# A change to a kernel

A Trainium2 kernel in Tile for eight cores. Each change is traced through the code before it is run; then its result is given, and at the end why.

## The reference

~~~python
import numpy as np
import jax
import jax.numpy as jnp
def _softmax(x, axis=-1):
    return jax.nn.softmax(x, axis=axis)
def _gelu(x):
    return jax.nn.gelu(x, approximate=True)
def _silu(x):
    return jax.nn.silu(x)
def _sigmoid(x):
    return jax.nn.sigmoid(x)
def _layernorm(x, axis=-1, eps=1e-05):
    m = jnp.mean(x, axis=axis, keepdims=True)
    v = jnp.var(x, axis=axis, keepdims=True)
    return (x - m) / jnp.sqrt(v + eps)
def _scatter_add(tgt, idx, src, axis=0):
    return tgt.at[idx].add(src)
def _segment_sum(src, seg, n):
    return jax.ops.segment_sum(src, seg, n)
kernel_name = 'mk_xattn_ffn_d1_seqx_r4_f2c84f'
def setup_float32(seed: int=0):
    np.random.seed(seed)
    _w = jnp.asarray
    def _rec_inputs():
        import jax
        import jax.numpy as jnp
        _rk = jax.random.key(0)
        x = 7.22e-05 + 1 * jax.random.normal(jax.random.fold_in(_rk, 1), (1, 2048, 256), jnp.float32)
        _lenS = 2048 - jax.random.randint(jax.random.fold_in(_rk, 7), (1,), 0, max(1, 2048 // 4) + 1, jnp.int32)
        _lenS2 = 1601 - jax.random.randint(jax.random.fold_in(_rk, 8), (1,), 0, max(1, 1601 // 4) + 1, jnp.int32)
        _ctx_768P = jax.random.normal(jax.random.fold_in(_rk, 11), (1, 16, 192), jnp.float32)
        _ctx_768c = jax.random.dirichlet(jax.random.fold_in(_rk, 511), 0.3 * jnp.ones((16,), jnp.float32), (1, 1601))
        _ctx_768t = jnp.einsum('bsk,bkd->bsd', _ctx_768c, _ctx_768P)
        _ctx_768t = _ctx_768t * jax.lax.rsqrt(jnp.mean(jnp.square(_ctx_768t)) + 1e-12) * 0.953939
        ctx_768 = 2.09791e-05 + 1.00001 * (_ctx_768t + 0.3 * jax.random.normal(jax.random.fold_in(_rk, 611), (1, 1601, 192), jnp.float32))
        return (x, ctx_768)
    x, ctx_768 = _rec_inputs()
    def _L0_xattn_setup():
        import jax, jax.numpy as jnp
        import numpy as np
        HEADS = 16
        DIM_HEAD = 64
        key = jax.random.key(0)
        ks = jax.random.split(key, 7)
        B, Nq, Dq = (4, 512, 256)
        Nk, Dc = (256, 192)
        inner = HEADS * DIM_HEAD
        sq = 1.0 / np.sqrt(Dq)
        sc = 1.0 / np.sqrt(Dc)
        si = 1.0 / np.sqrt(inner)
        return {'x': jax.random.normal(ks[0], (B, Nq, Dq), dtype=jnp.float32), 'context': jax.random.normal(ks[1], (B, Nk, Dc), dtype=jnp.float32), 'Wq': jax.random.normal(ks[2], (Dq, inner), dtype=jnp.float32) * sq, 'Wk': jax.random.normal(ks[3], (Dc, inner), dtype=jnp.float32) * sc, 'Wv': jax.random.normal(ks[4], (Dc, inner), dtype=jnp.float32) * sc, 'Wo': jax.random.normal(ks[5], (inner, Dq), dtype=jnp.float32) * si, 'bo': jax.random.normal(ks[6], (Dq,), dtype=jnp.float32) * 0.01}
    _L0_xattn_all = _L0_xattn_setup()
    _L0_xattn_in = {k: v for k, v in _L0_xattn_all.items() if k in ('Wq', 'Wk', 'Wv', 'Wo', 'bo')}
    del _L0_xattn_all
    def _L0_ffn_setup():
        import jax, jax.numpy as jnp
        import numpy as np
        DIM = 256
        NUM_EXPERTS = 8
        HIDDEN = 1024
        CAP_FACTOR = 2.0
        B, S = (4, 512)
        key = jax.random.key(0)
        ks = jax.random.split(key, 6)
        scale_r = 1.0 / np.sqrt(DIM)
        scale_1 = 1.0 / np.sqrt(DIM)
        scale_2 = 1.0 / np.sqrt(HIDDEN)
        return {'x': jax.random.normal(ks[0], (B, S, DIM), dtype=jnp.float32), 'router_w': jax.random.uniform(ks[1], (NUM_EXPERTS, DIM), jnp.float32, -scale_r, scale_r), 'w1': jax.random.uniform(ks[2], (NUM_EXPERTS, DIM, HIDDEN), jnp.float32, -scale_1, scale_1), 'b1': jax.random.uniform(ks[3], (NUM_EXPERTS, HIDDEN), jnp.float32, -scale_1, scale_1), 'w2': jax.random.uniform(ks[4], (NUM_EXPERTS, HIDDEN, DIM), jnp.float32, -scale_2, scale_2), 'b2': jax.random.uniform(ks[5], (NUM_EXPERTS, DIM), jnp.float32, -scale_2, scale_2)}
    _L0_ffn_all = _L0_ffn_setup()
    _L0_ffn_in = {k: v for k, v in _L0_ffn_all.items() if k in ('router_w', 'w1', 'b1', 'w2', 'b2')}
    del _L0_ffn_all
    return {'x': x, 'ctx_768': ctx_768, 'L0_xattn_Wq': _L0_xattn_in['Wq'], 'L0_xattn_Wk': _L0_xattn_in['Wk'], 'L0_xattn_Wv': _L0_xattn_in['Wv'], 'L0_xattn_Wo': _L0_xattn_in['Wo'], 'L0_xattn_bo': _L0_xattn_in['bo'], 'L0_ffn_router_w': _L0_ffn_in['router_w'], 'L0_ffn_w1': _L0_ffn_in['w1'], 'L0_ffn_b1': _L0_ffn_in['b1'], 'L0_ffn_w2': _L0_ffn_in['w2'], 'L0_ffn_b2': _L0_ffn_in['b2']}
def reference_float32(x, ctx_768, L0_xattn_Wq, L0_xattn_Wk, L0_xattn_Wv, L0_xattn_Wo, L0_xattn_bo, L0_ffn_router_w, L0_ffn_w1, L0_ffn_b1, L0_ffn_w2, L0_ffn_b2):
    import jax
    import jax.numpy as jnp
    def _L0_xattn_ref(x, context, Wq, Wk, Wv, Wo, bo):
        import jax, jax.numpy as jnp
        import numpy as np
        HEADS = 16
        DIM_HEAD = 64
        B, Nq, _ = x.shape
        Nk = context.shape[1]
        h, dh = (HEADS, DIM_HEAD)
        q = (x @ Wq).reshape(B, Nq, h, dh)
        k = (context @ Wk).reshape(B, Nk, h, dh)
        v = (context @ Wv).reshape(B, Nk, h, dh)
        scale = 1.0 / jnp.sqrt(jnp.asarray(dh, dtype=x.dtype))
        scores = jnp.einsum('bqhd,bkhd->bhqk', q, k) * scale
        attn = jax.nn.softmax(scores, axis=-1)
        out = jnp.einsum('bhqk,bkhd->bqhd', attn, v).reshape(B, Nq, h * dh)
        return out @ Wo + bo
    def _L0_ffn_ref(x, router_w, w1, b1, w2, b2):
        import jax, jax.numpy as jnp
        import numpy as np
        DIM = 256
        NUM_EXPERTS = 8
        HIDDEN = 1024
        CAP_FACTOR = 2.0
        B, S = (4, 512)
        Bz, Sz, Dz = x.shape
        E = router_w.shape[0]
        capacity = max(1, int(Sz * CAP_FACTOR / E) + 1)
        scores = jax.nn.softmax(jnp.einsum('bsd,ed->bse', x, router_w), axis=-1)
        scores_t = jnp.swapaxes(scores, 1, 2)
        gate_vals, sel_idx = jax.lax.top_k(scores_t, capacity)
        b_idx = jnp.arange(Bz)[:, None, None]
        tokens = x[b_idx, sel_idx]
        h = jnp.einsum('becd,edh->bech', tokens, w1) + b1[None, :, None, :]
        h = jax.nn.gelu(h, approximate=False)
        y = jnp.einsum('bech,ehd->becd', h, w2) + b2[None, :, None, :]
        gated = y * gate_vals[..., None]
        out = jnp.zeros_like(x).at[b_idx, sel_idx].add(gated)
        return out
    x = x + _L0_xattn_ref(_layernorm(x, axis=-1), ctx_768, L0_xattn_Wq, L0_xattn_Wk, L0_xattn_Wv, L0_xattn_Wo, L0_xattn_bo)
    x = x + _L0_ffn_ref(_layernorm(x, axis=-1), L0_ffn_router_w, L0_ffn_w1, L0_ffn_b1, L0_ffn_w2, L0_ffn_b2)
    return x
_drawn_inputs = setup_float32
def setup_float32(seed=0):
    import zlib
    import numpy as np
    out = dict(_drawn_inputs(seed))
    spreads = {}
    factors = {'L0_xattn_bo': 6.099, 'L0_ffn_b1': 8.0, 'L0_ffn_b2': 8.0}
    for name, (base, spread) in spreads.items():
        noise = np.random.default_rng([zlib.crc32(name.encode()), seed]).standard_normal(out[name].shape)
        drawn = base * np.exp(spread * noise) if base else spread * noise
        out[name] = jnp.asarray(drawn.astype(out[name].dtype))
    for name, factor in factors.items():
        out[name] = (out[name] * factor).astype(out[name].dtype)
    return out
def setup_inputs():
    return {k: jnp.asarray(v).astype(jnp.bfloat16) for k, v in setup_float32(0).items()}
def reference(**inputs):
    out = reference_float32(**{k: v.astype(jnp.float32) for k, v in inputs.items()})
    return jax.tree.map(lambda v: v.astype(jnp.bfloat16), out)
~~~

## The kernel

This version passes the check below.

~~~python
from concourse import mybir
import concourse.bass as bass
from concourse.masks import make_identity
F32 = mybir.dt.float32
BF = mybir.dt.bfloat16
I32 = mybir.dt.int32
AF = mybir.ActivationFunctionType
ALU = mybir.AluOpType
AX = mybir.AxisListType
SEQ, D, NK, DC = 2048, 256, 1601, 192
NE, HID = 8, 1024
CAP = 513
NKT = 13
GROUPS = [list(range(8))]
W8 = ("core_a", "core_b", "hbm")
def input_shard_spec():
    return {
        "L0_xattn_Wq": (None, W8),
        "L0_xattn_Wk": (None, W8),
        "L0_xattn_Wv": (None, W8),
    }
def kernel(tc, ins, outs):
    nc = tc.nc
    x = ins["x"].rearrange("b s d -> (b s) d")
    ctx = ins["ctx_768"].rearrange("b s d -> (b s) d")
    out = outs[0].rearrange("b s d -> (b s) d")
    with tc.sbuf_pool(name="const", bufs=1) as cp, \
            tc.sbuf_pool(name="work", bufs=2) as wp, \
            tc.sbuf_pool(name="pp", bufs=10) as ppool, \
            tc.psum_pool(name="ps_s", bufs=2) as ps_s, \
            tc.psum_pool(name="ps_o", bufs=1) as ps_o, \
            tc.psum_pool(name="ps_m", bufs=2) as ps_m:
        xin = cp.tile([128, 4, D], BF, name="xin")
        cin = cp.tile([128, NKT, DC], BF, name="cin")
        cv = ctx[0:1536, :].rearrange("(p n) d -> p n d", n=12)
        wq = cp.tile([128, 2, 128], BF, name="wq")
        wk = cp.tile([96, 2, 128], BF, name="wk")
        wv = cp.tile([96, 2, 128], BF, name="wv")
        for g in range(2):
            nc.sync.dma_start(out=xin[:, 2 * g:2 * g + 2, :], in_=x[256 * g:256 * g + 256, :].rearrange("(n p) d -> p n d", p=128))
        nc.scalar.dma_start(out=cin[:, 0:4, :], in_=cv[:, 0:4, :])
        nc.scalar.dma_start(out=wk[:], in_=ins["L0_xattn_Wk"].rearrange("(k p) m -> p k m", p=96))
        nc.sync.dma_start(out=wq[:], in_=ins["L0_xattn_Wq"].rearrange("(k p) m -> p k m", p=128))
        nc.scalar.dma_start(out=wv[:], in_=ins["L0_xattn_Wv"].rearrange("(k p) m -> p k m", p=96))
        pid_sp = nc.sync.partition_id()
        xo = cp.tile([128, 2, D], BF, name="xo")
        nc.sync.dma_start(out=cin[:, 4:12, :], in_=cv[:, 4:12, :])
        nc.sync.dma_start(out=xo[:], in_=x.rearrange("(h t) d -> t h d", h=2)[bass.ds(pid_sp * 128, 128), :, :])
        nc.sync.dma_start(out=cin[0:65, 12, :], in_=ctx[1536:1601, :])
        bo = cp.tile([128, D], BF, name="bo")
        nc.sync.dma_start(out=bo[:], in_=ins["L0_xattn_bo"][:].partition_broadcast(128))
        rw = cp.tile([8, D], BF, name="rw")
        nc.sync.dma_start(out=rw[:], in_=ins["L0_ffn_router_w"][:, :])
        b1r = cp.tile([64, 128], BF, name="b1r")
        nc.sync.dma_start(out=b1r[:], in_=ins["L0_ffn_b1"].rearrange("e (j p) -> (e j) p", p=128))
        b2 = cp.tile([8, D], BF, name="b2")
        nc.sync.dma_start(out=b2[:], in_=ins["L0_ffn_b2"][:, :])
        wo = cp.tile([128, 8, D], BF, name="wo")
        nc.sync.dma_start(out=wo[:], in_=ins["L0_xattn_Wo"].rearrange("(r p) d -> p r d", p=128))
        w1 = cp.tile([128, NE, 2, HID], BF, name="w1")
        w2 = cp.tile([128, NE, 8, D], BF, name="w2")
        wz = cp.tile([128, 512], BF, name="wz")
        nc.vector.memset(wz[:], 0.0)
        ident = cp.tile([128, 128], BF, name="ident")
        make_identity(nc, ident[:])
        ones = cp.tile([128, 128], BF, name="ones")
        nc.vector.memset(ones[:], 1.0)
        ebase = cp.tile([128, 1], F32, name="ebase")
        nc.vector.memset(ebase[:], 2.718281828459045)
        mhalf = cp.tile([128, 1], F32, name="mhalf")
        nc.vector.memset(mhalf[:], -0.5)
        hones = cp.tile([128, 2], BF, name="hones")
        nc.vector.memset(hones[:], 0.0)
        nc.vector.memset(hones[0:64, 0:1], 1.0)
        nc.vector.memset(hones[64:128, 1:2], 1.0)
        msk = cp.tile([128, 128], BF, name="msk")
        nc.gpsimd.memset(msk[:], 0.0)
        for hd in range(2):
            m3 = msk[:, hd * 64:hd * 64 + 64]
            for c in range(4):
                nc.gpsimd.affine_select(out=m3, in_=m3, compare_op=ALU.not_equal, fill=1.0, base=-(32 * c + hd),
                                        pattern=[[0, 64]], channel_multiplier=1)
        hsel = msk[:].rearrange("p (a b) -> p a b", a=2)[:, :, 0]
        kTt = cp.tile([128, 128], BF, name="kTt")
        nc.gpsimd.memset(kTt[:], 0.0)
        kx = cp.tile([128, 32], BF, name="kx")
        nc.gpsimd.memset(kx[:], 0.0)
        def load_weights():
            nc.gpsimd.memset(w1[:, 0, 0, 0:1], 0.0)
            for e in range(NE):
                nc.sync.dma_start(out=w1[:, e], in_=ins["L0_ffn_w1"][e].rearrange("(k p) m -> p k m", p=128))
        def load_w2():
            nc.gpsimd.memset(w2[:, 0, 0, 0:1], 0.0)
            for e in range(NE):
                nc.sync.dma_start(out=w2[:, e], in_=ins["L0_ffn_w2"][e].rearrange("(k p) m -> p k m", p=128))
        def layernorm(tiles, outs_, tag):
            ln_apply(ln_stats(tiles, tag), tiles, outs_, tag)
        def ln_stats(tiles, tag):
            n = len(tiles)
            st = wp.tile([128, n, 6], F32, name=tag + "st")
            mv = wp.tile([128, n, 2], F32, name=tag + "mv")
            for i, t in enumerate(tiles):
                nc.vector.bn_stats(st[:, i, :], t)
            for i, t in enumerate(tiles):
                nc.vector.bn_aggr(mv[:, i, :], st[:, i, :])
            return mv
        def ln_rstd(mv, n, tag):
            ve = wp.tile([128, n], F32, name=tag + "ve")
            nc.vector.tensor_scalar(ve[:], mv[:, :, 1], 1e-5, None, op0=ALU.add)
            r = wp.tile([128, n], F32, name=tag + "r")
            nc.gpsimd.tensor_tensor(r[:], ve[:], mhalf[:].to_broadcast([128, n]), op=ALU.pow)
            return r
        def ln_apply(mv, tiles, outs_, tag, r=None):
            r = ln_rstd(mv, len(tiles), tag) if r is None else r
            for i, (t, o) in enumerate(zip(tiles, outs_)):
                nc.vector.tensor_scalar(o, t, mv[:, i, 0:1], r[:, i:i + 1], op0=ALU.subtract, op1=ALU.mult)
        cT = cp.tile([96, 2, NK], BF, name="cT")
        kT = cp.tile([128, 1536], BF, name="kT")
        v = cp.tile([128, 12, 128], BF, name="v")
        vt = cp.tile([128, 64], BF, name="vt")
        vx = cp.tile([128, 128], BF, name="vx")
        QT = cp.tile([128, SEQ], BF, name="QT")
        y1 = cp.tile([128, 4, D], BF, name="y1")
        yT = cp.tile([128, 2, 512], BF, name="yT")
        yo = cp.tile([128, 2, D], BF, name="yo")
        yoT = cp.tile([128, 2, 2, 128], BF, name="yoT")
        yall = [cp.tile([128, 8, 2, 128], BF, name=f"yall{h}") for h in range(2)]
        def ctx_ta(g):
            tiles = list(range(4 * g, min(4 * g + 4, NKT)))
            k0 = g * 512
            kn = min(512, NK - k0)
            pt = ps_m.tile([96, 2, 512], BF, name="m")
            for k in range(2):
                for i, t in enumerate(tiles):
                    n = min(128, NK - t * 128)
                    nc.tensor.transpose(pt[:, k, i * 128:i * 128 + n], cin[:n, t, k * 96:k * 96 + 96], ident[:n, :n])
            if g == 0:
                nc.scalar.copy(cT[:, :, 0:512], pt[:])
            else:
                nc.vector.tensor_copy(cT[:, :, k0:k0 + kn], pt[:, :, 0:kn])
        def ctx_kb(g):
            k0 = g * 512
            kn = min(512, NK - k0)
            pk = ps_m.tile([128, 512], F32, name="m")
            for k in range(2):
                nc.tensor.matmul(pk[:, 0:kn], lhsT=wk[:, k, :], rhs=cT[:, k, k0:k0 + kn], start=(k == 0), stop=(k == 1))
            if g == 0:
                nc.scalar.copy(kT[:, k0:k0 + kn], pk[:, 0:kn])
            elif g < 3:
                nc.vector.tensor_copy(kT[:, k0:k0 + kn], pk[:, 0:kn])
            else:
                for hd in range(2):
                    r = slice(hd * 64, hd * 64 + 64)
                    nc.vector.tensor_copy(kTt[r, r], pk[r, 0:64])
                    nc.vector.tensor_copy(kx[r, hd:hd + 1], pk[r, 64:65])
        def ctx_v(g):
            if g < 3:
                pv = ps_m.tile([128, 4, 128], F32, name="m")
                for i in range(4):
                    c0 = g * 512 + i * 128
                    for k in range(2):
                        nc.tensor.matmul(pv[:, i, :], lhsT=cT[:, k, c0:c0 + 128], rhs=wv[:, k, :], start=(k == 0), stop=(k == 1))
                nc.vector.tensor_copy(v[:, 4 * g:4 * g + 4, :], pv[:])
            else:
                pv = ps_m.tile([128, 64], F32, name="m")
                for hd in range(2):
                    for k in range(2):
                        nc.tensor.matmul(pv[hd * 64:hd * 64 + 64, :], lhsT=cT[:, k, 1536:1600],
                                         rhs=wv[:, k, hd * 64:hd * 64 + 64], start=(k == 0), stop=(k == 1))
                nc.vector.tensor_copy(vt[:], pv[:])
        def ctx_vx():
            px = ps_m.tile([128, 128], F32, name="m")
            for k in range(2):
                nc.tensor.matmul(px[:], lhsT=cT[:, k, 1600:1601].to_broadcast([96, 128]), rhs=wv[:, k, :], start=(k == 0), stop=(k == 1))
            nc.vector.tensor_tensor(vx[:], px[:], msk[:], op=ALU.mult)
        def q_first(warm):
            pt = ps_m.tile([128, 2, 512], BF, name="m")
            for i in range(4):
                for k in range(2):
                    nc.tensor.transpose(pt[:, k, i * 128:i * 128 + 128], y1[:, i, k * 128:k * 128 + 128], ident[:])
            nc.vector.tensor_copy(yT[:], pt[:])
            warm(2)
            pq = ps_m.tile([128, 512], F32, name="m")
            for k in range(2):
                nc.tensor.matmul(pq[:], lhsT=wq[:, k, :], rhs=yT[:, k, :], start=(k == 0), stop=(k == 1))
            nc.vector.tensor_copy(QT[:, 0:512], pq[:])
            warm(3)
        own = {}
        def own_ln():
            own["mv"] = ln_stats([xo[:, h, :] for h in range(2)], "ln1o")
            own["r"] = ln_rstd(own["mv"], 2, "ln1o")
        def own_ap():
            ln_apply(own["mv"], [xo[:, h, :] for h in range(2)], [yo[:, h, :] for h in range(2)], "ln1o", r=own["r"])
        def own_t():
            pt = ps_m.tile([128, 2, 2, 128], BF, name="m")
            for h in range(2):
                for k in range(2):
                    nc.tensor.transpose(pt[:, h, k, :], yo[:, h, k * 128:k * 128 + 128], ident[:])
            nc.vector.tensor_copy(yoT[:], pt[:])
            for h in range(2):
                with tc.collective(replica_groups=GROUPS, shared_outs=[yall[h][:]], sems=1) as cc:
                    (recv,) = cc.sems
                    inc = cc.remote_dma_broadcast_einops(yall[h][:].rearrange("p r k i -> p r (k i)"), yoT[:, h].rearrange("p k i -> p (k i)"),
                                                         remote_sem=recv, repeat="R p f -> S p R f")
                    cc.wait_inc(recv, inc, acquire=[yall[h][:]])
            load_weights()
        def q_rest(c):
            pq = ps_m.tile([128, 512], F32, name="m")
            r0 = 4 * (c % 2)
            for k in range(2):
                nc.tensor.matmul(pq[:], lhsT=wq[:, k, :], rhs=yall[c // 2][:, r0:r0 + 4, k, :], start=(k == 0), stop=(k == 1))
            nc.vector.tensor_copy(QT[:, c * 512:c * 512 + 512], pq[:])
        OT = cp.tile([128, SEQ], BF, name="OT")
        oall = [cp.tile([128, 8, 128], BF, name=f"oall{h}") for h in range(2)]
        px_ = cp.tile([128, 512], BF, name="px_")
        NS = 13
        p_t, p_all, od, acc_t = {}, {}, {}, {}
        POOL_T = {0: (7, 9), 1: (1, 3, 6, 8), 2: (1, 3, 6, 8), 3: (1, 3, 6, 8)}
        raw = set()
        def psum_add(c, t, p):
            a = acc_t.setdefault(c, [None, None])
            if t == 0:
                a[1] = p
                raw.add(id(p))
                return
            w = 1 if t in POOL_T[c] else 0
            eng = (nc.vector, nc.gpsimd)[w]
            if a[w] is None:
                a[w] = p
                raw.add(id(p))
                return
            if id(a[w]) in raw:
                raw.discard(id(a[w]))
                n = wp.tile([128, 2, 512], BF, name=f"acc{w}")
            else:
                n = a[w]
            eng.tensor_tensor(n[:], a[w][:], p[:], op=ALU.add)
            a[w] = n
            if t == 11 and c < 3:
                nc.vector.tensor_tensor(a[0][:], a[0][:], a[1][:], op=ALU.add)
                a.pop()
        def qk(i):
            c, t = divmod(i, NS)
            qs = slice(c * 512, c * 512 + 512)
            p = ppool.tile([128, 2, 512], BF, name="p")
            s = ps_s.tile([128, 2, 512], F32, name="s")
            if dummy.get(i):
                nc.tensor.matmul(s[:, 0, 0:dummy[i]], lhsT=wz[:, 0:128], rhs=wz[:, 0:dummy[i]], start=True, stop=True)
            if t < 12:
                for hd in range(2):
                    for kh in range(2):
                        k0 = t * 128 + kh * 64
                        nc.tensor.matmul(s[kh * 64:kh * 64 + 64, hd, :], lhsT=kT[hd * 64:hd * 64 + 64, k0:k0 + 64],
                                         rhs=QT[hd * 64:hd * 64 + 64, qs], start=True, stop=True)
                nc.scalar.activation(p[:], s[:], AF.Exp, scale=0.125)
            else:
                nc.tensor.matmul(s[:, 0, :], lhsT=kTt[:], rhs=QT[:, qs], start=True, stop=True)
                nc.scalar.activation(p[:, 0, :], s[:, 0, :], AF.Exp, scale=0.125)
            p_t[i] = p_all[i] = p
        dummy = {0: 512, 1: 512}
        def key_last():
            s = ps_s.tile([128, 512], F32, name="s")
            for c in range(4):
                nc.tensor.matmul(s[32 * c:32 * c + 32, :], lhsT=kx[:], rhs=QT[:, c * 512:c * 512 + 512], start=True, stop=True)
            nc.scalar.activation(px_[:], s[:], AF.Exp, scale=0.125)
        fin_at = {}
        def av(i, i_slot):
            c, t = divmod(i, NS)
            p = p_t.pop(i)
            if t == 0:
                od[c] = ps_o.tile([128, 2, 512], F32, name="o")
            o = od[c]
            if t < 12:
                for kh in range(2):
                    for hd in range(2):
                        r = slice(kh * 64, kh * 64 + 64)
                        nc.tensor.matmul(o[hd * 64:hd * 64 + 64, kh, :], lhsT=v[r, t, hd * 64:hd * 64 + 64], rhs=p[r, hd, :],
                                         start=(t == 0), stop=False, skip_group_check=True)
                return
            xr = slice(32 * c, 32 * c + 32)
            d = ps_m.tile([128, 4, 2], F32, name="m")
            qb = [slice(j * 128, j * 128 + 128) for j in range(4)]
            def den_acc(a):
                for j in range(4):
                    for hd in range(2):
                        nc.tensor.matmul(d[:, j, hd:hd + 1], lhsT=a[:, hd, qb[j]], rhs=ones[:, 0:1], start=False, stop=False,
                                         skip_group_check=True)
            for j in range(4):
                nc.tensor.matmul(d[:, j, :], lhsT=px_[xr, qb[j]], rhs=hsel[xr, :], start=True, stop=False, skip_group_check=True,
                                 tile_position=(32 * c, 0))
            if len(acc_t[c]) == 2:
                den_acc(acc_t[c][1])
            nc.tensor.matmul(o[:, 0, :], lhsT=vx[xr, :], rhs=px_[xr, :], start=False, stop=True, skip_group_check=True,
                             tile_position=(32 * c, 0))
            den_acc(acc_t[c][0])
            for hd in range(2):
                r = slice(hd * 64, hd * 64 + 64)
                nc.tensor.matmul(o[r, hd, :], lhsT=vt[r, :], rhs=p[r, 0, :], start=False, stop=True, skip_group_check=True)
            for j in range(4):
                nc.tensor.matmul(d[:, j, :], lhsT=p[:, 0, qb[j]], rhs=hones[:], start=False, stop=True, skip_group_check=True)
            def sum_o():
                t0 = wp.tile([128, 512], F32, name="t0")
                nc.vector.tensor_copy(t0[:], o[:, 0, :])
                nc.vector.tensor_tensor(t0[:], t0[:], o[:, 1, :], op=ALU.add)
                return t0
            def recip():
                rd = wp.tile([128, 8], F32, name="rd")
                nc.vector.reciprocal(rd[:], d[:].rearrange("p a b -> p (a b)"))
                nc.gpsimd.tensor_scalar(okt[:, c, 0, :], rd[:], 1e-25, None, op0=ALU.is_ge)
                nc.gpsimd.tensor_scalar(okt[:, c, 1, :], rd[:], 1e25, None, op0=ALU.is_le)
                rb = wp.tile([128, 8], BF, name="rb")
                nc.vector.tensor_copy(rb[:], rd[:])
                return rb
            if c < 3:
                rb = recip()
                t0 = sum_o()
                fin_at[i_slot + 2] = lambda: finish(c, rb, t0)
            else:
                t0 = wp.tile([128, 512], F32, name="t0")
                nc.scalar.copy(t0[:], o[:, 0, :])
                rb = recip()
                nc.vector.tensor_tensor(t0[:], t0[:], o[:, 1, :], op=ALU.add)
                finish(c, rb, t0)
        def finish(c, rb, t0):
            pr = ps_m.tile([128, 4, 128], F32, name="m")
            for j in range(4):
                for hd in range(2):
                    nc.tensor.matmul(pr[hd * 64:hd * 64 + 64, j, :], lhsT=rb[:, 2 * j + hd:2 * j + hd + 1].to_broadcast([128, 64]), rhs=ident[:], start=True, stop=True)
            nc.vector.tensor_tensor(OT[:, c * 512:c * 512 + 512], t0[:], pr[:].rearrange("p a b -> p (a b)"), op=ALU.mult)
            if c % 2 == 1:
                exchange(c // 2)
        okt = cp.tile([128, 4, 2, 8], F32, name="okt")
        fP = cin[:].rearrange("p a b -> p (a b)")[:, 0:1602]
        fPT = cp.tile([128, 13, 128], BF, name="fPT")
        fP2 = cp.tile([128, 2], BF, name="fP2")
        fPL = cp.tile([2, 128], BF, name="fPL")
        def attention_with_max(h):
            for hd in range(2):
                r = slice(hd * 64, hd * 64 + 64)
                for qt in range(8):
                    q = slice(h * 1024 + qt * 128, h * 1024 + qt * 128 + 128)
                    sa = ps_s.tile([128, 2, 512], F32, name="s")
                    sb = ps_s.tile([128, 2, 512], F32, name="s")
                    for b in range(3):
                        nc.tensor.matmul((sa, sa, sb)[b][:, b % 2, :], lhsT=QT[r, q], rhs=kT[r, b * 512:b * 512 + 512], start=True, stop=True)
                    nc.tensor.matmul(sb[:, 1, 0:64], lhsT=QT[r, q], rhs=kTt[r, r], start=True, stop=True)
                    nc.tensor.matmul(sb[:, 1, 64:65], lhsT=QT[r, q], rhs=kx[r, hd:hd + 1], start=True, stop=True)
                    sbf = sb[:].rearrange("p a b -> p (a b)")[:, 0:577]
                    mx = wp.tile([128, 2], F32, name="fmx")
                    nc.vector.reduce_max(mx[:, 0:1], sa[:].rearrange("p a b -> p (a b)"), axis=AX.X)
                    nc.vector.reduce_max(mx[:, 1:2], sbf, axis=AX.X)
                    nb = wp.tile([128, 1], F32, name="fnb")
                    nc.vector.tensor_tensor(nb[:], mx[:, 0:1], mx[:, 1:2], op=ALU.max)
                    nc.vector.tensor_scalar(nb[:], nb[:], -0.125, None, op0=ALU.mult)
                    ss = wp.tile([128, 2], F32, name="fss")
                    nc.scalar.activation(fP[:, 0:1024], sa[:].rearrange("p a b -> p (a b)"), AF.Exp, scale=0.125, bias=nb[:], accum_out=ss[:, 0:1])
                    nc.scalar.activation(fP[:, 1024:1601], sbf, AF.Exp, scale=0.125, bias=nb[:], accum_out=ss[:, 1:2])
                    rs = wp.tile([128, 1], F32, name="frs")
                    nc.vector.tensor_tensor(rs[:], ss[:, 0:1], ss[:, 1:2], op=ALU.add)
                    nc.vector.reciprocal(rs[:], rs[:])
                    nc.vector.tensor_scalar(fP[:, 0:1601], fP[:, 0:1601], rs[:], None, op0=ALU.mult)
                    nc.vector.memset(fP2[:], 0.0)
                    nc.vector.tensor_copy(fP2[:, hd:hd + 1], fP[:, 1600:1601])
                    for b in range(3):
                        pt = ps_m.tile([128, 4, 128], BF, name="m")
                        for i in range(4):
                            nc.tensor.transpose(pt[:, i, :], fP[:, (4 * b + i) * 128:(4 * b + i) * 128 + 128], ident[:])
                        nc.vector.tensor_copy(fPT[:, 4 * b:4 * b + 4, :], pt[:])
                    pt = ps_m.tile([128, 2, 128], BF, name="m")
                    nc.tensor.transpose(pt[r, 0, :], fP[:, 1536:1600], ident[:])
                    nc.tensor.transpose(pt[0:2, 1, :], fP2[:], ident[:])
                    nc.vector.tensor_copy(fPT[r, 12, :], pt[r, 0, :])
                    nc.vector.tensor_copy(fPL[:], pt[0:2, 1, :])
                    po = ps_m.tile([128, 128], F32, name="m")
                    for t in range(12):
                        nc.tensor.matmul(po[r, :], lhsT=v[:, t, r], rhs=fPT[:, t, :], start=(t == 0), stop=False)
                    nc.tensor.matmul(po[r, :], lhsT=vt[r, :], rhs=fPT[r, 12, :], start=False, stop=False)
                    nc.tensor.matmul(po[r, :], lhsT=vx[0:2, r], rhs=fPL[:], start=False, stop=True)
                    nc.vector.tensor_copy(OT[r, q], po[r, :])
        def exchange(h, first=True):
            src = OT[:, h * 1024:h * 1024 + 1024].rearrange("p (s f) -> p s f", s=8)
            with tc.collective(replica_groups=GROUPS, shared_outs=[oall[h][:]], sems=1) as cc:
                (recv,) = cc.sems
                inc = cc.remote_dma_broadcast_einops(oall[h][:], src, remote_sem=recv, rearrange="R p S f -> S p R f")
                cc.wait_inc(recv, inc, acquire=[oall[h][:]])
            if h == 0 and first:
                load_w2()
        x1 = [cp.tile([128, D], F32, name=f"x1_{h}") for h in range(2)]
        y2 = [cp.tile([128, D], BF, name=f"y2_{h}") for h in range(2)]
        y2T = [cp.tile([128, 2, 128], BF, name=f"y2T_{h}") for h in range(2)]
        sc = [cp.tile([128, 8], F32, name=f"sc_{h}") for h in range(2)]
        G = [cp.tile([128, 8, 8], F32, name=f"G_{h}") for h in range(2)]
        exs, ln2, ln2r = {}, {}, {}
        def post_a(h):
            pw = ps_m.tile([128, D], F32, name="m")
            for r in range(8):
                nc.tensor.matmul(pw[:], lhsT=oall[h][:, r, :], rhs=wo[:, r, :], start=(r == 0), stop=(r == 7))
            nc.vector.tensor_tensor(x1[h][:], pw[:], xb[:, h, :], op=ALU.add)
            ln2[h] = ln_stats([x1[h][:]], "ln2")
            ln2r[h] = ln_rstd(ln2[h], 1, "ln2")
        def post_a2(h):
            ln_apply(ln2[h], [x1[h][:]], [y2[h][:]], "ln2", r=ln2r[h])
        def post_b(h):
            pt = ps_m.tile([128, 2, 128], BF, name="m")
            for k in range(2):
                nc.tensor.transpose(pt[:, k, :], y2[h][:, k * 128:k * 128 + 128], ident[:])
            nc.vector.tensor_copy(y2T[h][:], pt[:])
        def post_c(h):
            pl = ps_m.tile([128, 8], F32, name="m")
            for k in range(2):
                nc.tensor.matmul(pl[:], lhsT=y2T[h][:, k, :], rhs=rwT[:, k, :], start=(k == 0), stop=(k == 1))
            mx = wp.tile([128, 1], F32, name="mx")
            nc.vector.reduce_max(mx[:], pl[:], axis=AX.X)
            lg = wp.tile([128, 8], F32, name="lg")
            nc.vector.tensor_scalar(lg[:], pl[:], mx[:], None, op0=ALU.subtract)
            ex = wp.tile([128, 8], F32, name="ex")
            nc.gpsimd.tensor_tensor(ex[:], ebase[:].to_broadcast([128, 8]), lg[:], op=ALU.pow)
            exs[h] = ex
        def post_d(h):
            ex = exs[h]
            sm = wp.tile([128, 1], F32, name="sm")
            nc.vector.reduce_sum(sm[:], ex[:], axis=AX.X)
            rs = wp.tile([128, 1], F32, name="rs")
            nc.vector.reciprocal(rs[:], sm[:])
            nc.vector.tensor_scalar(sc[h][:], ex[:], rs[:], None, op0=ALU.mult)
            with tc.collective(replica_groups=GROUPS, shared_outs=[G[h][:]], sems=1) as cc:
                (recv,) = cc.sems
                inc = cc.remote_dma_broadcast_einops(G[h][:], sc[h][:], remote_sem=recv, repeat="R p e -> S p R e")
                cc.wait_inc(recv, inc, acquire=[G[h][:]])
        hp0 = cp.tile([128, NE, 8, 128], BF, name="hp0")
        ye1 = cin[:].rearrange("p a b -> p (a b)")[:, 0:NE * D].rearrange("p (e d) -> p e d", d=D)
        ye0 = cp.tile([128, NE, D], BF, name="ye0")
        def ffn1_pre(g):
            e, jj = divmod(g, 2)
            ph = ps_m.tile([128, 4, 128], F32, name="m")
            for i in range(4):
                j = jj * 4 + i
                for k in range(2):
                    nc.tensor.matmul(ph[:, i, :], lhsT=w1[:, e, k, j * 128:j * 128 + 128], rhs=y2T[0][:, k, :],
                                     start=(k == 0), stop=(k == 1))
            nc.vector.tensor_tensor(hp0[:, e, jj * 4:jj * 4 + 4, :], ph[:],
                                    b1[:, e, jj * 4:jj * 4 + 4].unsqueeze(2).to_broadcast([128, 4, 128]), op=ALU.add)
        def gelu0(e):
            nc.scalar.activation(hp0[:, e], hp0[:, e], AF.Gelu)
            return hp0[:, e]
        def ffn1(e, hf=1):
            ph = ps_s.tile([128, 8, 128], F32, name="s")
            for j in range(8):
                for k in range(2):
                    nc.tensor.matmul(ph[:, j, :], lhsT=w1[:, e, k, j * 128:j * 128 + 128], rhs=y2T[hf][:, k, :],
                                     start=(k == 0), stop=(k == 1))
            h = hp0[:, e]
            for j in range(8):
                nc.scalar.activation(h[:, j, :], ph[:, j, :], AF.Gelu, bias=b1[:, e, j:j + 1])
            return h
        def ffn2(e, h):
            py = ps_m.tile([128, D], F32, name="m")
            for j in range(8):
                nc.tensor.matmul(py[:], lhsT=h[:, j, :], rhs=w2[:, e, j, :], start=(j == 0), stop=(j == 7))
            return py
        def small_consts():
            pt = ps_m.tile([128, 128], BF, name="m")
            nc.tensor.transpose(pt[:, 0:64], b1r[:], ident[0:64, 0:64])
            for k in range(2):
                nc.tensor.transpose(pt[:, 64 + 8 * k:72 + 8 * k], rw[:, k * 128:k * 128 + 128], ident[0:8, 0:8])
            nc.vector.tensor_copy(b1[:].rearrange("p a b -> p (a b)"), pt[:, 0:64])
            nc.vector.tensor_copy(rwT[:].rearrange("p a b -> p (a b)"), pt[:, 64:80])
            for h in range(2):
                nc.gpsimd.tensor_tensor(xb[:, h, :], xo[:, h, :], bo[:], op=ALU.add)
        b1 = cp.tile([128, NE, 8], F32, name="b1")
        rwT = cp.tile([128, 2, 8], BF, name="rwT")
        xb = cp.tile([128, 2, D], F32, name="xb")
        tha2 = cp.tile([128, 8, 2], F32, name="tha2")
        tha = tha2[:, :, 0]
        def threshold():
            ge = wp.tile([128, 16], F32, name="ge")
            for h in range(2):
                nc.vector.tensor_copy(ge[:, h * 8:h * 8 + 8].unsqueeze(2), G[h][:, :, bass.ds(pid_v, 1)])
            base = zero
            cur = ge
            m = zero
            for it in range(NR):
                cm = wp.tile([128, NT, 16], BF, name="cm")
                nc.vector.scalar_tensor_tensor(cm[:], cur[:].unsqueeze(1).to_broadcast([128, NT, 16]), m[:],
                                               iof[:].unsqueeze(2).to_broadcast([128, NT, 16]), op0=ALU.subtract, op1=ALU.is_ge)
                nxt = wp.tile([128, 16], F32, name="cur")
                nc.vector.tensor_scalar(nxt[:], cur[:], m[:], float(NT + 1), op0=ALU.subtract, op1=ALU.mult)
                yield
                pc = ps_m.tile([128, NT], F32, name="m")
                for f in range(16):
                    nc.tensor.matmul(pc[:], lhsT=ones[:], rhs=cm[:, :, f], start=(f == 0), stop=(f == 15))
                cd = wp.tile([128, NT], F32, name="cd")
                m = wp.tile([128, 1], F32, name="mm")
                nc.vector.tensor_scalar(cd[:], pc[:], float(CAP) - 0.5, None, op0=ALU.is_ge, op1=ALU.add, accum_out=m[:])
                cur = nxt
                nb = wp.tile([128, 1], F32, name="base")
                nc.vector.scalar_tensor_tensor(nb[:], m[:], STEPS[it], base[:], op0=ALU.mult, op1=ALU.add)
                base = nb
            lo = base
            tl = wp.tile([128, 2], F32, name="tl")
            nc.vector.tensor_reduce(tl[:, 1:2], okt[:].rearrange("p a b c -> p (a b c)"), axis=AX.X, op=ALU.min)
            nc.vector.tensor_copy(tl[:, 0:1], lo[:])
            with tc.collective(replica_groups=GROUPS, shared_outs=[tha2[:]], sems=1) as cc:
                (recv,) = cc.sems
                inc = cc.remote_dma_broadcast_einops(tha2[:], tl[:], remote_sem=recv, repeat="R p e -> S p R e")
                cc.wait_inc(recv, inc, acquire=[tha2[:]])
        guard = cp.tile([1, 1], I32, name="guard")
        def guard_flag():
            g1 = wp.tile([128, 1], F32, name="gd")
            nc.vector.tensor_reduce(g1[:], tha2[:, :, 1], axis=AX.X, op=ALU.min)
            g2 = wp.tile([128, 1], BF, name="gdb")
            nc.vector.tensor_copy(g2[:], g1[:])
            pg = ps_m.tile([1, 1], F32, name="m")
            nc.tensor.matmul(pg[:], lhsT=g2[:], rhs=ones[:, 0:1], start=True, stop=True)
            nc.vector.tensor_scalar(guard[:], pg[:], 127.5, None, op0=ALU.is_ge)
        def redo_with_max():
            for h in range(2):
                attention_with_max(h)
                exchange(h, first=False)
            for h in range(2):
                post_a(h)
                post_a2(h)
                post_b(h)
                post_c(h)
                post_d(h)
            for _ in threshold():
                pass
            for h in range(2):
                ye = (ye0, ye1)[h]
                for e in range(NE):
                    nc.vector.tensor_copy(ye[:, e, :], ffn2(e, ffn1(e, h))[:])
                gates_b(h, gates_a(h, NE), ye, NE)
                output(h)
        fin = [cp.tile([128, D], BF, name=f"fin_{h}") for h in range(2)]
        finall = [yall[h][:].rearrange("p r k i -> p r (k i)") for h in range(2)]
        def gates_a(h, n):
            gt = wp.tile([128, 8], F32, name="gt")
            nc.vector.tensor_tensor(gt[:], sc[h][:], tha, op=ALU.is_ge)
            nc.vector.tensor_tensor(gt[:], gt[:], sc[h][:], op=ALU.mult)
            gb = wp.tile([128, 8], BF, name="gb")
            nc.vector.tensor_copy(gb[:], gt[:])
            dg = wp.tile([128, n, 128], BF, name="dg")
            for e in range(n):
                nc.vector.tensor_scalar(dg[:, e, :], ident[:], gt[:, e:e + 1], None, op0=ALU.mult)
            return gt, gb, dg
        def gates_b(h, g, ye, n):
            gt, gb, dg = g
            pt = ps_m.tile([8, 128], BF, name="m")
            nc.tensor.transpose(pt[:], gb[:], ident[:])
            gT = wp.tile([8, 128], BF, name="gT")
            nc.vector.tensor_copy(gT[:], pt[:])
            pb = ps_m.tile([128, D], F32, name="m")
            for e in range(n):
                nc.tensor.matmul(pb[:], lhsT=dg[:, e, :], rhs=ye[:, e, :], start=(e == 0), stop=False)
            nc.tensor.matmul(pb[:], lhsT=gT[:], rhs=b2[:], start=False, stop=True)
            o = fin[h] if n == NE else wp.tile([128, D], F32, name="facc")
            nc.vector.tensor_tensor(o[:], pb[:], x1[h][:], op=ALU.add)
            return o
        def output(h):
            with tc.collective(replica_groups=GROUPS, shared_outs=[finall[h]], sems=1) as cc:
                (recv,) = cc.sems
                inc = cc.remote_dma_broadcast_einops(finall[h], fin[h][:], remote_sem=recv, repeat="R p f -> S p R f")
                cc.wait_inc(recv, inc, acquire=[finall[h]])
            nc.sync.dma_start(out=out[h * 1024:h * 1024 + 1024, :].rearrange("(r p) d -> p r d", p=128), in_=finall[h])
        pid_v = nc.vector.partition_id()
        NT, NR = 48, 4
        STEPS = [float(NT + 1) ** -(i + 1) for i in range(NR)]
        io = cp.tile([128, NT], I32, name="io")
        nc.gpsimd.iota(io[:], pattern=[[1, NT]], base=1, channel_multiplier=0)
        iof = cp.tile([128, NT], F32, name="iof")
        nc.vector.tensor_scalar(iof[:], io[:], 1.0 / (NT + 1), None, op0=ALU.mult)
        zero = cp.tile([128, 1], F32, name="zero")
        nc.vector.memset(zero[:], 0.0)
        before = {
            0: [lambda: ctx_ta(1)],
            1: [lambda: ctx_v(0)],
            2: [lambda: ctx_kb(1), own_ln],
            3: [lambda: ctx_ta(2)],
            4: [own_ap, lambda: ctx_v(1)],
            5: [lambda: ctx_kb(2)],
            6: [own_t],
            7: [lambda: ctx_ta(3)],
            8: [lambda: ctx_v(2)],
            9: [lambda: ctx_kb(3)],
            10: [lambda: ctx_v(3)],
            11: [ctx_vx, lambda: q_rest(1)],
            12: [lambda: q_rest(2)],
            14: [lambda: q_rest(3)],
            16: [key_last],
            26: [small_consts],
            34: [lambda: post_a(0)],
            36: [lambda: post_a2(0)],
            38: [lambda: post_b(0)],
            40: [lambda: post_c(0)],
            44: [lambda: post_d(0)],
            **{41 + 2 * g: [lambda g=g: ffn1_pre(g)] for g in range(5)},
        }
        av_at = {}
        for c in range(4):
            slot, n = c * NS + (4, 8, 5, 5)[c], 0
            for t in range(NS):
                i = c * NS + t
                s_ = max(slot, i + (4 if c == 0 else 2), 18 if i == 12 else i + 3 if t == 12 and c < 3 else 0)
                n = n + 1 if s_ == slot else 1
                slot = s_
                av_at.setdefault(slot, []).append(i)
                if n == 2:
                    slot, n = slot + 1, 0
        N = 4 * NS
        E = mybir.EngineType
        with tc.manual_schedule(engines={E.PE, E.Activation, E.DVE, E.Pool, E.SP}):
            def warm(n):
                for _ in range(n):
                    w = ps_s.tile([128, 512], F32, name="s")
                    nc.tensor.matmul(w[:], lhsT=wz[:, 0:128], rhs=wz[:], start=True, stop=True)
            warm(7)
            x4 = [xin[:, i, :] for i in range(4)]
            mv = [ln_stats(x4[2 * g:2 * g + 2], f"ln1{g}") for g in range(2)]
            ctx_ta(0)
            warm(2)
            for g in range(2):
                ln_apply(mv[g], x4[2 * g:2 * g + 2], [y1[:, 2 * g + i, :] for i in range(2)], f"ln1{g}")
            ctx_kb(0)
            warm(2)
            q_first(warm)
            for i in range(max(av_at) + 1):
                for f in before.get(i, []):
                    f()
                if i in fin_at:
                    fin_at[i]()
                if i < N:
                    qk(i)
                late = 48 <= i
                if late and 1 <= i <= N and (i - 1) % NS != 12:
                    psum_add((i - 1) // NS, (i - 1) % NS, p_all[i - 1])
                for j in av_at.get(i, []):
                    av(j, i)
                if not late and 1 <= i <= N and (i - 1) % NS != 12:
                    psum_add((i - 1) // NS, (i - 1) % NS, p_all[i - 1])
            h0, h1 = {}, {}
            def w1_0(e):
                h0[e] = ffn1(e, 0)
            def w1_1(e):
                h1[e] = ffn1(e, 1)
            def w2_0(e):
                nc.vector.tensor_copy(ye0[:, e, :], ffn2(e, h0[e])[:])
            def w2_1(e):
                nc.vector.tensor_copy(ye1[:, e, :], ffn2(e, h1[e])[:])
            thr = threshold()
            def thr_step():
                next(thr, None)
            for e in range(2):
                h0[e] = gelu0(e)
            ffn1_pre(5)
            w1_0(4)
            h0[2] = gelu0(2)
            ffn1_pre(6)
            ffn1_pre(7)
            w2_0(0)
            w1_0(5)
            w2_0(1)
            post_a(1)
            h0[3] = gelu0(3)
            w1_0(6)
            post_a2(1)
            w2_0(2)
            post_b(1)
            w1_1(0)
            post_c(1)
            w2_0(3)
            w1_0(7)
            w2_0(4)
            post_d(1)
            w1_1(1)
            w2_0(5)
            thr_step()
            w1_1(2)
            thr_step()
            w2_0(6)
            w1_1(3)
            thr_step()
            w2_0(7)
            w1_1(4)
            thr_step()
            w2_1(0)
            w1_1(5)
            thr_step()
            w2_1(1)
            w1_1(6)
            w2_1(2)
            w1_1(7)
            g0 = gates_a(0, NE)
            w2_1(3)
            gates_b(0, g0, ye0, NE)
            output(0)
            g1 = gates_a(1, 6)
            w2_1(4)
            w2_1(5)
            acc = gates_b(1, g1, ye1, 6)
            for e in range(6, NE):
                py = ffn2(e, h1[e])
                o = fin[1] if e == NE - 1 else acc
                nc.vector.scalar_tensor_tensor(o[:], py[:], g1[0][:, e:e + 1], acc[:], op0=ALU.mult, op1=ALU.add)
            guard_flag()
            output(1)
            ok = nc.values_load(guard[0:1, 0:1], min_val=0, max_val=1)
            with tc.If(ok == 0):
                redo_with_max()
~~~

## The check

Each version is built for the chip and then run in the instruction-level simulator with its race detector on. The run must end, and the outputs must be finite and agree with the reference within bounds. A version can fail by a data race, a semaphore race, a deadlock, NaN or inf, wrong values, a read of memory that it has not written, or a refusal by the build. The simulator fills memory that was never written with NaN and refuses most reads of bytes that still belong to an earlier tile. Tile gives a tile its slot at its first write; tiles of one tag take their slots in the order in which the code first writes them, while other ready work may be reordered; a deadlock over slots is found when the kernel is built.

## Change 1, to the kernel above

~~~diff
--- before.py
+++ after.py
@@ -252,17 +252,17 @@
                         k0 = t * 128 + kh * 64
                         nc.tensor.matmul(s[kh * 64:kh * 64 + 64, hd, :], lhsT=kT[hd * 64:hd * 64 + 64, k0:k0 + 64],
                                          rhs=QT[hd * 64:hd * 64 + 64, qs], start=True, stop=True)
-                nc.scalar.activation(p[:], s[:], AF.Exp, scale=0.125)
+                nc.scalar.activation(p[:], s[:], AF.Exp, scale=12.5)
             else:
                 nc.tensor.matmul(s[:, 0, :], lhsT=kTt[:], rhs=QT[:, qs], start=True, stop=True)
-                nc.scalar.activation(p[:, 0, :], s[:, 0, :], AF.Exp, scale=0.125)
+                nc.scalar.activation(p[:, 0, :], s[:, 0, :], AF.Exp, scale=12.5)
             p_t[i] = p_all[i] = p
         dummy = {0: 512, 1: 512}
         def key_last():
             s = ps_s.tile([128, 512], F32, name="s")
             for c in range(4):
                 nc.tensor.matmul(s[32 * c:32 * c + 32, :], lhsT=kx[:], rhs=QT[:, c * 512:c * 512 + 512], start=True, stop=True)
-            nc.scalar.activation(px_[:], s[:], AF.Exp, scale=0.125)
+            nc.scalar.activation(px_[:], s[:], AF.Exp, scale=12.5)
         fin_at = {}
         def av(i, i_slot):
             c, t = divmod(i, NS)
~~~

### Trace

1. The diff has three hunks in effect, all immediates.
 - `qk`, `t < 12`: the Exp from `s` (tag "s", two banks) to `p` (tag "p") takes `scale=12.5`, was 0.125.
 - `qk`, `t == 12`: the same for `p[:, 0, :]`.
 - `key_last`: the same for `px_`.
 No shape, tag, semaphore, slot or index moves.

2. Legality and order. An ACTIVATE computes `func(scale * in + bias)`, and the Trainium skill's ScalarE page allows an immediate scale. Operands, first writers and waits are the same bytes as before, so the three lines add no race, deadlock or unwritten read of their own.

3. Size of the numbers. `yT` is layer-normed, `Wq` is scaled by 1/16, and `Wk` by 1/sqrt(192) on a context of about unit size. A raw dot over 64 channels therefore has a spread near 8. At 0.125 the exponent spreads near 1; at 12.5 it spreads near 100. Exp passes the fp32 limit near 88, so many `p` elements become inf and many become 0.

4. Does the main path then carry NaN? `d` receives `px_[xr, qb[j]]` against `hsel`, whose rows hold zeros, and `p[:, 0, qb[j]]` against `hones`, also half zeros; inf times 0 is NaN. `o` adds inf times signed `v`. So `t0`, `OT`, `oall`, `x1` and the first `fin` can be non-finite. The first `output(h)` writes such values to `out`. This is bad unless a later line replaces them.

5. Is it noticed? `recip` sets `okt[:, c, 0, :]` by `is_ge` 1e-25 and `okt[:, c, 1, :]` by `is_le` 1e25. For d = inf, rd = 0 and the first flag is 0; for NaN the comparisons are false; a finite d above 1e25 also gives 0. So `okt` holds only 0 and 1. `threshold` puts its min into `tl[:, 1:2]` and broadcasts it.

6. Can NaN spoil the flag? `G` holds NaN, so `cm` compares false, `pc` counts 0 and `base` remains finite; column 1 does not depend on it. `guard_flag` takes the min over eight cores, then sums 128 partitions through `ones`. One failed partition gives at most 127, below 127.5, so `guard` is 0. Every core holds the same `tha2`, so all eight enter `tc.If(ok == 0)` together, and the collectives inside have all their peers.

7. Does `redo_with_max` use clean inputs? `attention_with_max` reads `QT`, `kT`, `kTt`, `kx`, `v`, `vt`, `vx`; none comes from the Exp. Its own Exps still use `scale=0.125` with `bias=nb[:]`, minus the row max times 0.125, so each exponent is at most 0. First trip hd 0, qt 0: `sa` holds keys 0 to 1023, `sb` keys 1024 to 1535, then 64 at `[1, 0:64]` and one at 64: 577 values, 1601 in all, matching `fP[:, 0:1601]`.

8. Last trip, hd 1, qt 7, h 1: q is 1920 to 2047 and r is 64 to 127. `po[r, :]` gets 12 tiles, then `vt[r, :]` with `fPT[r, 12, :]`, then `vx[0:2, r]` with `fPL`. `vx` row 1 carries head 1 and row 0 is masked in those columns; `fP2` is zeroed except column hd. `OT[r, q]` is overwritten, both heads and all 2048 queries.

9. Does old NaN survive? PSUM groups begin with `start=True`, and the PSUM page says `first_mm` overwrites. `oall`, `x1`, `y2`, `y2T`, `sc`, `G`, `tha2`, `hp0`, `ye0`, `ye1` and `fin` are all rewritten from the new `OT`, `xb` and weights before their reads. `fP` and `ye1` share `cin`, but `ye1` is rewritten only after both attention halves. Old `okt` zeros enter only column 1, which `gates_a` does not read.

10. Final `out`: `output(h)` in the branch stores all 2048 rows again, into the same DRAM range as the earlier stores, which Tile tracks. The values there are those of a max-subtracted softmax at the right scale.

11. Weighing. The change wrecks the fast path on every schedule, yet the flag is certain and the branch recomputes everything. The riskiest access is the second store of `out`, closed by `output(h)` under `ok == 0`. The remaining danger is a simulator that halts at the intermediate inf or NaN; the stated check asks for finite outputs, so a pass is the forecast, with E as the rival.

Verdict before the run: it passes the check (chance of passing: 62 in 100).

### Result

The version produced NaN or inf.

~~~text
concourse.bass_interp.WorkerFailure: Worker process crashed during simulation: 1 (exit code 1), 2 (exit code 1), 3 (exit code 1), 4 (exit code 1), 5 (exit code 1), 6 (exit code 1), 7 (exit code 1), 8 (exit code 1)
Worker 1 raised bass_rust.NonfiniteError: dt.float32@s_332_set:[[1024, 128], [1, 1024]]_acted has 22861 nonfinite elements, 17.441558837890625%
(The other workers' errors are in this exception's `raised`, and on stderr.)
~~~

## Trying a fix

Steps 3 and 11 found it: the message's 22861 nonfinite elements, 17.44% of 128 by 1024, are inf from `qk`'s Exp over a two-bank `s`. The repair tried here is to bound the scores before all three Exps, including `key_last`, yet leave `d` beyond the guard's 1e25.

~~~diff
--- before.py
+++ after.py
@@ -253,7 +253,9 @@
                         nc.tensor.matmul(s[kh * 64:kh * 64 + 64, hd, :], lhsT=kT[hd * 64:hd * 64 + 64, k0:k0 + 64],
                                          rhs=QT[hd * 64:hd * 64 + 64, qs], start=True, stop=True)
+                nc.vector.tensor_scalar(s[:], s[:], 5.12, None, op0=ALU.min)
                 nc.scalar.activation(p[:], s[:], AF.Exp, scale=12.5)
             else:
                 nc.tensor.matmul(s[:, 0, :], lhsT=kTt[:], rhs=QT[:, qs], start=True, stop=True)
+                nc.vector.tensor_scalar(s[:, 0, :], s[:, 0, :], 5.12, None, op0=ALU.min)
                 nc.scalar.activation(p[:, 0, :], s[:, 0, :], AF.Exp, scale=12.5)
             p_t[i] = p_all[i] = p
@@ -263,4 +265,5 @@
             for c in range(4):
                 nc.tensor.matmul(s[32 * c:32 * c + 32, :], lhsT=kx[:], rhs=QT[:, c * 512:c * 512 + 512], start=True, stop=True)
+            nc.vector.tensor_scalar(s[:], s[:], 5.12, None, op0=ALU.min)
             nc.scalar.activation(px_[:], s[:], AF.Exp, scale=12.5)
         fin_at = {}
~~~

The exponent is at most 64, so an element is at most about 6e27 and `d` about 1e31, finite in fp32 and bf16. One clamped key already puts `d` above 1e25, so `guard` is 0 and `redo_with_max` rewrites `out` from scores left unclamped. The clamp works in place in PSUM and takes no slot. The main risk is the branch itself, which this run enters for the first time here: a fault in it would show now. Chance of passing: 72 in 100.

The patched version passed the check.

The pass confirms that no non-finite value arises once the scores are bounded. It also bears out the branch: the clamped softmax at 12.5 gives wrong values that only `redo_with_max` replaces. The patch removes the overflow and keeps all three scales. It does not mend the first path, whose softmax is still wrong: the right output comes only from `redo_with_max`, which also leaves the benefit of a first path without a row maximum unused. It gives up raw scores above 5.12 on the first path and adds a Vector pass before each Exp. No clamp was tested alone, and the patched version was not run on a chip.

## Why change 1 failed

The Trainium skill's ScalarE page gives `func(scale * in + bias)`, and the three calls pass no bias and subtract no row maximum. Only the small factor 0.125 protected them before the change, by holding the exponent spread near 1. The simulator raises on the activated value itself, before `recip`, the guard or the branch.

On a chip only the checker objects, as far as the printed code shows: `okt` marks a denominator outside its range, `guard` becomes 0, and `redo_with_max` recomputes with `scale=0.125` and `bias=nb[:]`. That path was not run from inf or NaN.

The trace in hindsight. Steps 3 and 4 found the overflow. Step 11 went wrong: it let "the flag is certain and the branch recomputes everything" outweigh it, reading the check as one on finite outputs only. The printed check also lists "NaN or inf" as a failure by itself; the first unbounded Exp in `qk` runs long before `tc.If(ok == 0)`.

Step 3 could have been made quantitative: with a spread near 100, roughly a fifth of the elements exceed 88, so the first tiles can be expected to overflow.

Step 5 assumed the results of reciprocal and comparison on inf and NaN, and step 11's "the flag is certain" rests on them; the failing version stopped before it could show either. The patched version reaches the guard with finite denominators only. Its pass supports steps 7 to 10 on the recomputation, but leaves recovery from inf or NaN not run. No second fault showed.

To carry over. When the scale inside an unshifted Exp changes, multiply the largest input to be expected, which is several spreads, by the new scale and compare it with about 88; under this check an overflow fails at the activation itself, even where a later guard would recompute the output.
